# A change to a kernel

A Trainium2 kernel in raw Bass. Each change is traced through the code before it is run; then its result is given, and at the end why.

## The inputs

From the reference program:

~~~python
kernel_name = 'mk_sandwich_d1_jaxref_r8_afa092'
_drawn_inputs = setup_inputs
def setup_inputs(seed: int=0):
    np.random.seed(seed)
    _w = jnp.asarray
    def _L0_attn_setup():
        import jax, jax.numpy as jnp
        import numpy as np
        B, S, E, H = (4, 512, 128, 16)
        D = E // H
        def _phi(x):
            return jax.nn.elu(x) + 1.0
        key = jax.random.key(seed)
        k1, k2, k3 = jax.random.split(key, 3)
        x = jax.random.normal(k1, (B, S, E), dtype=jnp.float32)
        W_qkv = jax.random.normal(k2, (E, 3 * E), dtype=jnp.float32) * E ** (-0.5)
        b_qkv = jnp.zeros((3 * E,), dtype=jnp.float32)
        W_proj = jax.random.normal(k3, (E, E), dtype=jnp.float32) * E ** (-0.5)
        b_proj = jnp.zeros((E,), dtype=jnp.float32)
        return {'x': x, 'W_qkv': W_qkv, 'b_qkv': b_qkv, 'W_proj': W_proj, 'b_proj': b_proj}
    _L0_attn_in = _L0_attn_setup()
    def _L0_ffn_setup():
        import jax, jax.numpy as jnp
        import numpy as np
        EPS = 1e-05
        LN_EPS = 1e-05
        NUM_EXPERTS = 8
        TOP_K = 2
        HIDDEN = 128
        INTER = 256
        def _swiglu(x, wg, wu, wd):
            return jax.nn.silu(x @ wg) * (x @ wu) @ wd
        key = jax.random.key(seed)
        ks = jax.random.split(key, 10)
        B, S, H, I, E = (8, 512, HIDDEN, INTER, NUM_EXPERTS)
        std_h = 1.0 / np.sqrt(H)
        std_i = 1.0 / np.sqrt(I)
        return {'x': jax.random.normal(ks[0], (B, S, H), dtype=jnp.float32), 'ln_scale': jnp.ones((H,), dtype=jnp.float32), 'ln_bias': jnp.zeros((H,), dtype=jnp.float32), 'gate_w': jax.random.normal(ks[1], (E, H), dtype=jnp.float32) * 0.01, 'Wg': jax.random.normal(ks[2], (E, H, I), dtype=jnp.float32) * std_h, 'Wu': jax.random.normal(ks[3], (E, H, I), dtype=jnp.float32) * std_h, 'Wd': jax.random.normal(ks[4], (E, I, H), dtype=jnp.float32) * std_i, 'sWg': jax.random.normal(ks[5], (H, I), dtype=jnp.float32) * std_h, 'sWu': jax.random.normal(ks[6], (H, I), dtype=jnp.float32) * std_h, 'sWd': jax.random.normal(ks[7], (I, H), dtype=jnp.float32) * std_i}
    _L0_ffn_in = _L0_ffn_setup()
    _d = {'L0_attn_x': _L0_attn_in['x'], 'L0_attn_W_qkv': _L0_attn_in['W_qkv'], 'L0_attn_b_qkv': _L0_attn_in['b_qkv'], 'L0_attn_W_proj': _L0_attn_in['W_proj'], 'L0_attn_b_proj': _L0_attn_in['b_proj'], 'L0_ffn_ln_scale': _L0_ffn_in['ln_scale'], 'L0_ffn_ln_bias': _L0_ffn_in['ln_bias'], 'L0_ffn_gate_w': _L0_ffn_in['gate_w'], 'L0_ffn_Wg': _L0_ffn_in['Wg'], 'L0_ffn_Wu': _L0_ffn_in['Wu'], 'L0_ffn_Wd': _L0_ffn_in['Wd'], 'L0_ffn_sWg': _L0_ffn_in['sWg'], 'L0_ffn_sWu': _L0_ffn_in['sWu'], 'L0_ffn_sWd': _L0_ffn_in['sWd']}
    _x0 = _d['L0_attn_x']
    _d['L0_attn_x'] = jax.random.normal(jax.random.fold_in(jax.random.key(seed), 1), (8, 1024, 128), dtype=_x0.dtype)
    del _x0
    return _d
def setup_inputs(seed=0):
    import zlib
    import numpy as np
    out = dict(_drawn_inputs(seed))
    spreads = {'L0_attn_b_qkv': (0.0, 0.1),
     'L0_attn_b_proj': (0.0, 0.1),
     'L0_ffn_ln_scale': (1.0, 0.2),
     'L0_ffn_ln_bias': (0.0, 0.1)}
    factors = {}
    for name, (base, spread) in spreads.items():
        noise = np.random.default_rng([zlib.crc32(name.encode()), seed]).standard_normal(out[name].shape)
        drawn = base * np.exp(spread * noise) if base else spread * noise
        out[name] = jnp.asarray(drawn.astype(out[name].dtype))
    for name, factor in factors.items():
        out[name] = (out[name] * factor).astype(out[name].dtype)
    return out
~~~

## The kernel

This version passes the check below. Parts that the changes do not touch are left out, as marked.

~~~python
import concourse.bass as bass
from concourse import mybir
from contextlib import ExitStack
P = 128
E = 128
B, S = 8, 1024
NT = S // P
HEADS, D = 16, 8
INTER = 256
IC = INTER // P
NE = 8
TOK = B * S
W = 2 * P
CAP = TOK + W
ROW = E + 16
UNITS = 2 * TOK // W + NE
SLOTS = NE * CAP + NE * W
# ... lines 18 to 29 stand in the diff
LN_EPS = 1e-5
EPS = 1e-5
SHIFT = 17
X_STATS_AT = (16, 18, 19, 21, 22, 24, 25, 27)
# ... lines 34 to 51 left out
KEEP = 2 * NT * E + NT
def program(nc, x, w_qkv, b_qkv, w_proj, b_proj, ln_scale, ln_bias, gate_w, wg, wu, wd, swg, swu, swd, out):
    f32, f32r, bf16, i32 = mybir.dt.float32, mybir.dt.float32r, mybir.dt.bfloat16, mybir.dt.int32
    ALU, ACT, AX = mybir.AluOpType, mybir.ActivationFunctionType, mybir.AxisListType
    ds = bass.ds
    x_v = x.rearrange("b (p t) f -> b p (t f)", t=NT)
    out_v = out.rearrange("b (p t) f -> b p (t f)", t=NT)
    wgu_dram = nc.dram_tensor("wgu_dram", (NE, P, 2, 2 * INTER), f32, kind="Internal").ap()
    slots_dram = nc.dram_tensor("slots_dram", (SLOTS, ROW), f32, kind="Internal").ap()
# ... lines 61 to 63 left out
    with ctx:
        def sb(name, shape, dt=f32):
            return ctx.enter_context(nc.sbuf_tensor(name, shape, dt))
        def pb(name):
            return ctx.enter_context(nc.psum_tensor(name, [P, 512], f32))
        def sem(name):
            return ctx.enter_context(nc.semaphore(name))
# ... lines 71 to 99 left out
        keep = sb("keep", [P, B, KEEP])
# ... lines 101 to 106 left out
        q_e = sb("q_e", [P, 2, 512])
# ... lines 108 to 120 left out
        sum_r, gap_r, mean_r, var_r = (sb(f"{i}_r", [P, 2 * NT]) for i in ("sum", "gap", "mean", "var"))
        ve_a, nt_a, r_a = (sb(f"{i}_a", [P, NT]) for i in ("ve", "nt", "r"))
# ... lines 123 to 125 left out
        ve = sb("ve", [P, 2 * NT])
# ... lines 127 to 142 left out
        esum = sb("esum", [P, NT])
        den = sb("den", [P, NT])
        wden = sb("wden", [P, NT])
        pos = sb("pos", [P, NT, NE])
        slot_f = sb("slot_f", [P, 2 * NT])
# ... lines 148 to 157 stand in the diff
        cnt = sb("cnt", [P, NE])
        tl_i = sb("tl_i", [P, NE], i32)
        tl_s = sb("tl_s", [P, NE], i32)
        tl = sb("tl", [P, NE])
# ... lines 162 to 164 left out
        past = sb("past", [P, UNITS, NE])
        pk_sum = sb("pk_sum", [P, UNITS])
        pk_i = sb("pk_i", [P, UNITS], i32)
        unit_row = sb("unit_row", [P, UNITS], i32)
        unit_e = sb("unit_e", [P, 2 + UNITS])
        unit_ei = sb("unit_ei", [P, UNITS], i32)
        own_terms = sb("own_terms", [P, GROUPS, QU])
        own_f = sb("own_f", [P, GROUPS])
        own_i = sb("own_i", [P, GROUPS], i32)
        before_i = sb("before_i", [P, GROUPS], i32)
        unit_pack = sb("unit_pack", [P, GROUPS], i32)
        unit_ef = sb("unit_ef", [P, UNITS])
        unit_w = sb("unit_w", [P, UNITS], i32)
        pad_f = sb("pad_f", [P, NE])
# ... lines 179 to 185 stand in the diff
        bank_g = [pb("bank_g0"), pb("bank_g1")]
        bank_h = [pb("bank_h0"), pb("bank_h1")]
        ring = [bank_g[0], bank_h[0], bank_g[1], bank_h[1]]
        w_loaded, sw_loaded, ew_loaded = sem("w_loaded"), sem("sw_loaded"), sem("ew_loaded")
# ... lines 190 to 199 left out
        gate_ps, up_ps, y_ps, xbT_ps = sem("gate_ps"), sem("up_ps"), sem("y_ps"), sem("xbT_ps")
        cnt_ps = sem("cnt_ps")
        sgate_ps, sup_ps, sy_ps = sem("sgate_ps"), sem("sup_ps"), sem("sy_ps")
        xnT_sb, q_exp, kv_exp, uT_sb, r_done = sem("xnT_sb"), sem("q_exp"), sem("kv_exp"), sem("uT_sb"), sem("r_done")
        xbT_hi = sem("xbT_hi")
# ... lines 205 to 211 stand in the diff
        dve = sem("dve")
        sp_passed = sem("sp_passed")
        dve_passed, pool_passed = sem("dve_passed"), sem("pool_passed")
        att_sb, pq_sb, pk_sb, kvm_sb = sem("att_sb"), sem("pq_sb"), sem("pk_sb"), sem("kvm_sb")
        x1_done = sem("x1_done")
        r_ready, oh_ready, slots_ready, rc_ready = sem("r_ready"), sem("oh_ready"), sem("slots_ready"), sem("rc_ready")
        hid_sb, xbT_lo, yi_sb = sem("hid_sb"), sem("xbT_lo"), sem("yi_sb")
        w_split = sem("w_split")
        shid_sb = sem("shid_sb")
        pads_ready, table_ready = sem("pads_ready"), sem("table_ready")
# ... lines 222 to 228 stand in the diff
        pair_sum, pair_read = sem("pair_sum"), sem("pair_read")
        def of(b, n, k=0):
            return b * n + k
        def is_int(b):
            return isinstance(b, int)
        def w_unit(i):
            return wgu[0][:, i % WSLOTS * 2:i % WSLOTS * 2 + 2, :]
        def pair(b):
            places = [wgu[1][:, i * NE // 2:(i + 1) * NE // 2, :].bitcast(f32).rearrange("p e n -> p (e n)") for i in range(2)]
            places += [hid_s[:, :, :, :].rearrange("p a c n -> p (a c n)"), pad_rows[:, :, :].rearrange("p e n -> p (e n)")[:, 0:2 * NT * E]]
            return places[b % SLOTS_C].rearrange("p (t c n) -> p t c n", c=2, n=E)
        def late(b):
            return is_int(b) and b >= B - LATE
        def uT_at(b):
            return xnT if is_int(b) and b == B - 1 else uT
        def kept(b, a, z):
            return keep[:, ds(b, 1), a:z].rearrange("p b n -> p (b n)")
        def schedule(step):
            for s in range(B + 2):
                step(s, s % 2)
        def has(b):
            return not is_int(b) or 0 <= b < B
        block = ctx.enter_context(nc.Block())
        @block.sync
        def _(sp):
            def load_x(b):
                if b >= 2:
                    sp.wait_ge(x_loaded[b % 2], 16 * (b // 2))
                sp.dma_start(kept(b, 0, NT * E), x_v[b, :, :]).then_inc(x_loaded[b % 2], 16)
# ... lines 258 to 265 left out
            sp.dma_start(swgu[:, 0:INTER], swg).then_inc(sw_loaded, 16)
            sp.dma_start(swgu[:, INTER:2 * INTER], swu).then_inc(sw_loaded, 16)
            sp.dma_start(swdn[:, :].rearrange("p (c n) -> p c n", c=IC), swd.rearrange("(c p) n -> p c n", p=P)).then_inc(sw_loaded, 16)
            for h in range(2):
                e = slice(h * NE // 2, (h + 1) * NE // 2)
                stage = gu_stage[:, h, :].rearrange("p (e n) -> p e n", e=NE // 2)
                sp.dma_start(stage[:, :, 0:INTER], wg[e, :, :].rearrange("e p n -> p e n")).then_inc(ew_loaded, 16)
                sp.dma_start(stage[:, :, INTER:2 * INTER], wu[e, :, :].rearrange("e p n -> p e n")).then_inc(ew_loaded, 16)
# ... lines 274 to 276 left out
            sp.dma_start(slots_dram[NE * CAP:SLOTS, :].rearrange("(p e) n -> p (e n)", p=P),
                         spare_rows.rearrange("p e n -> p (e n)")).then_inc(spare_in, 16)
            for b in range(2, B):
                if b == 4:
                    sp.wait_ge(spare_in, 16)
                if b == B - 2:
# ... lines 283 to 287 left out
            for e in range(NE):
                row = sp.value_load(pad_i[0:1, e:e + 1], min_val=0, max_val=NE * CAP - W)
                sp.dma_start(slots_dram[ds(row, W), :].rearrange("(p t) n -> p (t n)", t=TILES),
                             pad_rows[:, TILES * e:TILES * e + TILES, :].rearrange("p t n -> p (t n)")).then_inc(pads_in, 16)
            def load_weights(n, i):
                e = sp.value_load(unit_ei[0:1, ds(n, 1)], min_val=0, max_val=NE - 1)
                sp.dma_start(w_unit(i).bitcast(f32).rearrange("p a n -> p (a n)"),
                             wgu_dram[ds(e, 1), :, :, :].rearrange("e p a n -> p (e a n)")).then_inc(w_in[i % WSLOTS], 16)
# ... lines 296 to 302 stand in the diff
                load_weights(i, i)
            sp.wait_ge(pads_in, 16 * NE)
            for lane in lane_out:
                sp.wait_ge(lane, 16 * (2 * NT // LANES) * B)
            for i in range(QU):
                load_unit(i, i)
            with sp.Fori(0, GROUPS - 1) as j:
                for i in range(QU):
                    sp.wait_ge(up_ps, of(j, QU, i + 1))
                    sp.sem_inc(sp_passed, 1)
                    load_weights(j * QU + i + WSLOTS, i)
                    if i % HALF == 0:
                        sp.wait_ge(yi_sb, of(j, 2, i // HALF + 1))
                        sp.sem_inc(sp_passed, 1)
                    load_unit(j * QU + i + QU, i)
            for i in range(QU - WSLOTS):
                sp.wait_ge(up_ps, UNITS - QU + i + 1)
                load_weights(UNITS - QU + i + WSLOTS, i)
            def load_pair(b):
                if b >= SLOTS_C:
# ... lines 323 to 332 stand in the diff
            for b in range(SLOTS_C + 2):
                load_pair(b)
            for b in range(B):
                store(b)
                if b + SLOTS_C + 2 < B:
                    load_pair(b + SLOTS_C + 2)
            sp.wait_ge(stored, 16 * B)
        @block.gpsimd
        def _(pool):
# ... lines 342 to 360 left out
            for i in range(QU):
# ... lines 362 to 378 left out
            pool.sem_inc(spares, 1)
# ... lines 380 to 384 left out
            for stage, (hi, lo) in halves:
                g.tensor_tensor(lo, stage, hi.bitcast(f32), ALU.subtract).then_inc(w_split, 1)
            def scatter(k, par):
                pool.wait_ge(slots_ready, k + 1)
                for i in range(2 * NT):
                    t, c = divmod(i, 2)
                    if i % LANES == 0:
                        if k < B - 1 and (k or i):
                            for lane in lane_out:
                                pool.wait_ge(lane, 16 * (k * (2 * NT // LANES) + i // LANES))
                        pool.sem_inc(pool_passed, 1)
                    g.indirect_dma_start(slots_dram, bass.IndirectOffsetOnAxis(ap=slot_i[par][:, c * NT + t:c * NT + t + 1], axis=0),
                                         u_row[par][:, t, :], None).then_inc(lane_out[i % LANES], 16)
            for k in range(B):
                scatter(k, k % 2)
            def scatter_y(n_, i, half):
                h, k = i // HALF, i % HALF
                if k == 0:
                    pool.wait_ge(yi_sb, half)
                for t in range(TILES):
                    pool.wait_ge(y_sb, TILES * n_ + t + 1)
                    pool.sem_inc(pool_passed, 1)
                    at = TILES * k + t
                    g.indirect_dma_start(routed_dram, bass.IndirectOffsetOnAxis(ap=yi[:, h, at:at + 1], axis=0), yb[h][:, at, :], None).then_inc(y_out[h], 16)
# ... lines 409 to 427 stand in the diff
            pe.wait_ge(consts, 1)
            pe.wait_ge(setup_ps, 1)
            mm(bank_h[0][:, 0:NE], ones[:, :], gate_s[:, :], start=True, stop=True)
            mm(bank_h[0][:, NE:2 * NE], ln_bi_w[:, :], gate_t[:, :], start=True, stop=True).then_inc(setup_ps, 1)
            def attn(k, uses):
                pe.wait_ge(kvm_sb, of(k, 1, 1))
                pe.wait_ge(pq_sb, of(k, 2, 2))
                for i in uses:
# ... lines 436 to 439 left out
                    for h in range(2):
                        t = 2 * i + h
                        last = mm(bank_p[i % 2][:, 256 * h:256 * h + E + HEADS], pqT[:, t * P:(t + 1) * P], kvm[:, :], start=True, stop=True)
                    last.then_inc(attn_ps, 1)
            def transpose_xn(f):
                pe.wait_ge(xn_act, of(f, 1, 1))
                for i in range(2):
# ... lines 447 to 456 left out
                    for t in range(4 * i, 4 * i + 4):
                        last = nc.tensor.transpose(bank_t[i][:, (t % 4) * P:(t % 4 + 1) * P], xn[:, t, :], ident[:, :])
                    last.then_inc(xnT_ps, 1)
            def queries(f):
                for i in range(2):
# ... lines 462 to 465 left out
                    mm(bank_p[i][:, :], wqkv[:, 0:E], xnT[:, i * 512:(i + 1) * 512], start=False, stop=True).then_inc(q_ps, 1)
            def keys_values(f):
                for i in range(4):
# ... lines 469 to 472 left out
                    for h in range(2):
# ... lines 474 to 476 left out
                        last = mm(o, xnT[:, t * P:(t + 1) * P], wqkv[:, E:3 * E], start=False, stop=True)
                    last.then_inc(kv_ps, 1)
                for t in range(NT):
                    if t % 2 == 0:
                        pe.wait_ge(pk_sb, of(f, 4, t // 2 + 1))
                    last = mm(bank_t[0][:, 0:E + 1], pk[:, t, :], v1[:, t, :], start=t == 0, stop=t == NT - 1)
                last.then_inc(sum_ps, 1)
            def shared(m, par, stage):
# ... lines 485 to 487 left out
                first = is_int(m) and m == 0 and half == 0
                def gate_up(c, which):
                    bank = ring[(k + 2 * c + which) % 4]
                    last = mm(bank[:, :], swgu[:, which * INTER + c * P:which * INTER + (c + 1) * P], uT_at(m)[:, half * 512:(half + 1) * 512], start=True, stop=True)
                    last.then_inc(sup_ps if which else sgate_ps, 1)
# ... lines 493 to 506 left out
                if stage in (4, 6):
                    pe.wait_ge(shid_sb, of(m, 4, 2 * half + 2))
                    for t in range(4):
                        for c in range(IC):
                            last = mm(ring[k % 4][:, t * P:(t + 1) * P], hid_s[:, half, c, t * P:(t + 1) * P], swdn[:, c * E:(c + 1) * E], start=c == 0, stop=c == IC - 1)
                    last.then_inc(sy_ps, 1)
            def transpose_u(k, par, uses):
                for i in uses:
# ... lines 515 to 517 left out
                    for t in range(4 * i, 4 * i + 4):
                        last = nc.tensor.transpose(bank_t[1 - i][:, (t % 4) * P:(t % 4 + 1) * P], u_row[par][:, t, 0:E], ident[:, :])
                    last.then_inc(uT_ps, 1)
            def logits(k):
                for t in range(NT):
                    if t % 4 == 0:
                        pe.wait_ge(uT_sb, of(k, 2, t // 4 + 1))
                    last = mm(bank_t[1][:, t * NE:(t + 1) * NE], uT_at(k)[:, t * P:(t + 1) * P], gate_c[:, :], start=True, stop=True)
                last.then_inc(logit_ps, 1)
            def ranks(m):
# ... lines 528 to 533 left out
                mm(o[:, 64:128], ones_bf[:, 0:P], total_bf[:, :].unsqueeze(1).to_broadcast([P, NT, NE]), start=False, stop=True).then_inc(rank_ps, 1)
# ... lines 535 to 559 left out
            def late_stages(a, z):
                for i in range(a, z):
                    shared(B - LATE + i // STAGES, (B - LATE + i // STAGES) % 2, i % STAGES)
                    if i == COUNT_AT:
                        pe.wait_ge(oh_ready, B + 1)
                        mm(bank_t[0][:, 0:NE], ones_bf[:, 0:P], total_bf[:, :], start=True, stop=True).then_inc(cnt_ps, 1)
# ... lines 566 to 572 left out
            pe.wait_ge(sy_sb, 2 * B)
# ... lines 574 to 576 left out
            def load_pack(j):
                pe.reg_load(pack_reg, unit_pack[0:1, ds(j, 1)])
            def group_experts():
                at = {i: 3 * (i if i >= 0 else QU + 2 + i) for i in range(-2, QU)}
                number = pe.snap(pack_reg, min_val=0, max_val=(1 << 3 * (QU + 2)) - 1)
# ... lines 582 to 628 stand in the diff
            A = nc.scalar.activation
            def xnT_of(f):
                for i in range(2):
                    act.wait_ge(xnT_ps, of(f, 2, i + 1))
                    A(xnT[:, i * 512:(i + 1) * 512], bank_t[i][:, :], ACT.Copy).then_inc(xnT_sb, 1)
            def exps(f):
                for i in range(2):
                    act.wait_ge(q_ps, of(f, 2, i + 1))
                    A(q_e[:, i, :], bank_p[i][:, :], ACT.Exp, bias=minus1[:, 0:1]).then_inc(q_exp, 1)
                for i in range(4):
                    act.wait_ge(kv_ps, of(f, 4, i + 1))
                    o = bank_p[i % 2][:, :].rearrange("p (h n) -> p h n", h=2)
                    A(v1[:, 2 * i:2 * i + 2, 0:E], o[:, :, E:2 * E], ACT.Copy)
                    A(k_e[:, i % 2, :, :], o[:, :, 0:E], ACT.Exp, bias=minus1[:, 0:1]).then_inc(kv_exp, 1)
            def silu_of(n_, i):
                act.wait_ge(gate_ps, n_ + 1)
                A(act_g[:, i, :], bank_g[i][:, :], ACT.Silu).then_inc(silu, 1)
            def u_of(k, par):
                act.wait_ge(norm_done, of(k, 1, 3))
                for t in range(NT // 2, NT):
                    ins = A(u_row[par][:, t, 0:E], kept(k, t * E, (t + 1) * E), ACT.Identity, bias=nb_r[par][:, t:t + 1], scale=r_r[par][:, NT + t:NT + t + 1])
                ins.then_inc(u_act, 1)
            def xn_of(f, par):
                act.wait_ge(norm_done, of(f, 1, 1))
                for t in range(NT):
                    ins = A(xn[:, t, :], kept(f, t * E, (t + 1) * E), ACT.Identity, bias=nb_r[par][:, NT + t:NT + t + 1], scale=r_r[par][:, 2 * NT + t:2 * NT + t + 1])
                ins.then_inc(xn_act, 1)
            def router_exp(m):
                act.wait_ge(r_ready, of(m, 1, 1))
                A(r_exp[:, :, :], r_in[:, :, :], ACT.Exp).then_inc(r_done, 1)
            def uT_of(k, i):
                act.wait_ge(uT_ps, of(k, 2, i + 1))
                A(uT_at(k)[:, i * 512:(i + 1) * 512], bank_t[1 - i][:, :], ACT.Copy).then_inc(uT_sb, 1)
            def step(s, par):
# ... lines 663 to 667 left out
                if is_int(s) and s == B:
# ... lines 669 to 672 left out
                if is_int(k) and k == B - 1:
# ... lines 674 to 689 left out
            def shared(m, par, stage):
                half = 1 if stage in (3, 5, 6) else 0
                k = par * 2 + half
                if stage in (0, 2, 3, 5):
                    c = 1 if stage in (2, 5) else 0
                    act.wait_ge(sgate_ps, of(m, 4, 2 * half + c + 1))
                    if not (is_int(m) and m == 0 and half == 0):
                        act.wait_ge(shid_sb, of(m, 4, 2 * half + c - 1))
                    A(act_s[:, c, :], ring[(k + 2 * c) % 4][:, :], ACT.Silu).then_inc(ssilu, 1)
                if stage in (4, 6):
                    act.wait_ge(sy_ps, of(m, 2, half + 1))
                    A(kept(m, (NT + 4 * half) * E, (NT + 4 * half + 4) * E), ring[k % 4][:, :], ACT.Copy).then_inc(sy_sb, 1)
            def late_stages(a, z):
                for i in range(a, z):
                    shared(B - LATE + i // STAGES, (B - LATE + i // STAGES) % 2, i % STAGES)
            act.wait_ge(setup_ps, 3)
            xn_of(0, 0)
            xnT_of(0)
# ... lines 708 to 714 stand in the diff
                if not first and k == 0:
                    act.wait_ge(y_out[h], j * 16 * NT)
                for t in range(TILES):
                    at = TILES * k + t
# ... lines 719 to 740 stand in the diff
                    for t in range(act_tiles):
                        y = kept(first + h, (NT + t) * E, (NT + t + 1) * E)
                        at = slice(h * NT + t, h * NT + t + 1)
                        ins = A(y, y, ACT.Identity, bias=shift[:, g % 2, at], scale=r_c[:, g % 2, at])
                    ins.then_inc(y_normed, 1)
        @block.vector
        def _(dv):
            v = nc.vector
            base, n = [0], [0]
            def inc(ins):
                n[0] += 1
                ins.then_inc(dve, 1)
                return n[0]
            def wait(k=None):
                dv.wait_ge(dve, base[0] + (n[0] if k is None else k))
# ... lines 756 to 758 left out
            def rsqrt(dst, var, t):
                k = inc(v.tensor_scalar(dst.bitcast(i32), var.bitcast(i32), -0.5, float(0x5f3759df), ALU.mult, ALU.add))
                yield
                for _ in range(3):
                    wait(k)
                    k = inc(v.tensor_tensor(t, dst, dst, ALU.mult))
                    yield
                    wait(k)
                    k = inc(v.scalar_tensor_tensor(out=t, in0=t, scalar=-0.5, in1=var, op0=ALU.mult, op1=ALU.mult))
                    yield
                    wait(k)
# ... lines 770 to 788 stand in the diff
                    if t < NT - 1:
                        yield
                return k
            def moments(st, mean2, sums, gap, var, eps, k):
                wait(k)
                inc(v.scalar_tensor_tensor(out=sums, in0=st[:, :, 2], scalar=eps, in1=st[:, :, 5], op0=ALU.add, op1=ALU.add))
                k = inc(v.tensor_tensor(gap, st[:, :, 1], st[:, :, 4], ALU.subtract))
                yield
                inc(v.tensor_tensor(mean2, st[:, :, 1], st[:, :, 4], ALU.add))
                wait(k)
                k = inc(v.scalar_tensor_tensor(out=gap, in0=gap, scalar=0.25, in1=gap, op0=ALU.mult, op1=ALU.mult))
                yield
                wait(k)
                k = inc(v.scalar_tensor_tensor(out=var, in0=sums, scalar=1.0 / E, in1=gap, op0=ALU.mult, op1=ALU.add))
                yield
                wait(k)
# ... lines 805 to 808 left out
            def weights_setup():
                dv.wait_ge(consts, 1)
                dv.wait_ge(w_loaded, 16 * 7)
                inc(v.tensor_scalar(gate_s[:, :], gate_t[:, :], ln_sc[:, 0:1], None, ALU.mult))
                v.tensor_scalar(ln_bi_w[:, :], ones[:, :], ln_bi[:, 0:1], None, ALU.mult).then_inc(setup_ps, 1)
                c = inc(v.tensor_scalar(bias3[0:3, 0:2 * E], bias3[0:3, 0:2 * E], 1.0, None, ALU.add))
                yield
                for i in range(3):
# ... lines 817 to 820 left out
                    c = inc(v.scalar_tensor_tensor(out=bias_acc[0:3, :], in0=bias_part[0:3, :], scalar=ident[0:3, i:i + 1], in1=bias_acc[0:3, :], op0=ALU.mult, op1=ALU.add))
                    yield
                    if i < 2:
                        c = inc(v.tensor_tensor(bias3[0:3, :], bias3[0:3, :], bias_part[0:3, :], ALU.subtract))
# ... lines 825 to 828 left out
                v.tensor_copy(gate_b[:, :], bank_h[0][:, NE:2 * NE])
                v.scalar_tensor_tensor(out=gate_c[:, :], in0=bank_h[0][:, 0:NE], scalar=-1.0 / E, in1=gate_s[:, :], op0=ALU.mult, op1=ALU.add).then_inc(setup_ps, 1)
                yield
            def phi(f):
                for i in range(2):
                    dv.wait_ge(q_exp, of(f, 2, i + 1))
                    v.scalar_tensor_tensor(out=pqT[:, i * 512:(i + 1) * 512], in0=q_e[:, i, :], scalar=1.0, in1=bank_p[i][:, :],
                                           op0=ALU.min, op1=ALU.max).then_inc(pq_sb, 1)
                    yield
                for i in range(4):
                    dv.wait_ge(kv_exp, of(f, 4, i + 1))
                    v.scalar_tensor_tensor(out=pk[:, 2 * i:2 * i + 2, :], in0=k_e[:, i % 2, :, :], scalar=1.0,
                                           in1=bank_p[i % 2][:, :].rearrange("p (h n) -> p h n", h=2)[:, :, 0:E],
# ... lines 842 to 844 left out
                v.tensor_tensor(kvm[:, 0:E].rearrange("p (h m) -> p h m", m=D), bank_t[0][:, 0:E].rearrange("p (h m) -> p h m", m=D),
                                head_mask[:, :].unsqueeze(2).to_broadcast([P, HEADS, D]), ALU.mult)
                v.tensor_scalar(kvm[:, E:E + HEADS], head_mask[:, :], bank_t[0][:, E:E + 1], None, ALU.mult).then_inc(kvm_sb, 1)
                yield
# ... lines 849 to 855 stand in the diff
                        count = of(m, 4, 2 * half + c + 1)
                        dv.wait_ge(ssilu, count)
                        dv.wait_ge(sup_ps, count)
                        if not (is_int(m) and m == 0):
                            dv.wait_ge(sy_ps, of(m, 2, half - 1))
                        v.tensor_tensor(hid_s[:, half, c, :], act_s[:, c, :], ring[(par * 2 + half + 2 * c + 1) % 4][:, :], ALU.mult).then_inc(shid_sb, 1)
                        yield
            def attention(f):
                for i in range(4):
                    dv.wait_ge(attn_ps, of(f, 4, i + 1))
                    a = bank_p[i % 2][:, :].rearrange("p (h n) -> p h n", h=2)
# ... lines 867 to 872 left out
                    for h in range(2):
                        last = v.tensor_tensor(att[:, 2 * i + h, :].rearrange("p (h m) -> p h m", m=D), a[:, h, 0:E].rearrange("p (h m) -> p h m", m=D),
                                               zr[:, i % 2, h, :].unsqueeze(2).to_broadcast([P, HEADS, D]), ALU.mult)
                    last.then_inc(att_sb, 1)
                    yield
                dv.wait_ge(att_sb, of(f, 4, 4))
            def residual(k, par):
                x1 = kept(k, 0, NT * E).rearrange("p (t n) -> p t n", n=E)
                for t in range(NT):
                    last = v.scalar_tensor_tensor(out=x1[:, t, :], in0=att[:, t, :], scalar=r_a[:, t:t + 1], in1=kept(k, t * E, (t + 1) * E), op0=ALU.mult, op1=ALU.add)
                    if t < NT - 1:
                        yield
                last.then_inc(x1_done, 1)
                v.scalar_tensor_tensor(out=kept(k, 2 * NT * E, KEEP), in0=mean_a[:, :], scalar=-0.5, in1=r_a[:, :], op0=ALU.mult, op1=ALU.mult)
                yield
                dv.wait_ge(x1_done, of(k, 1, 1))
                dv.sem_inc(dve_passed, 1)
                yield from tile_stats(lambda t: x1[:, t, :], lambda t: st_r[par][:, t, :])
            def x_stats(g, par):
                dv.wait_ge(x_loaded[par], (g - par) * 8 + 16)
                dv.sem_inc(dve_passed, 1)
                yield from tile_stats(lambda t: kept(g, t * E, (t + 1) * E), lambda t: st_r[par][:, NT + t, :])
                yield
            def norms(k, g, par):
# ... lines 897 to 908 left out
                if k is not None and (not is_int(k) or k >= 2):
                    for lane in lane_out:
                        dv.wait_ge(lane, 16 * (2 * NT // LANES) * (k - 1))
                    dv.sem_inc(dve_passed, 1)
                v.scalar_tensor_tensor(out=nb_r[par][:, a:z], in0=mean_r[:, a:z], scalar=-0.5, in1=r_r[par][:, NT + a:NT + z], op0=ALU.mult, op1=ALU.mult).then_inc(norm_done, 1)
                yield
            def u_rows(k, par):
# ... lines 916 to 920 left out
                dv.sem_inc(dve_passed, 1)
                for t in range(NT // 2):
                    last = v.tensor_scalar(u_row[par][:, t, 0:E], kept(k, t * E, (t + 1) * E), r_r[par][:, NT + t:NT + t + 1], nb_r[par][:, t:t + 1], ALU.mult, ALU.add)
                    if t < NT // 2 - 1:
                        yield
                last.then_inc(u_dve, 1)
# ... lines 927 to 936 left out
            def router(m, par):
# ... lines 938 to 966 left out
                v.tensor_tensor(r_in[:, :, NE], m2[:, :], m1[:, :], ALU.subtract).then_inc(r_ready, 1)
# ... lines 968 to 988 left out
            def weights(m, par):
# ... lines 990 to 1004 left out
                v.scalar_tensor_tensor(out=u_row[par][:, :, E + 3], in0=r_exp[:, :, NE], scalar=-1.0, in1=wden[:, :], op0=ALU.add, op1=ALU.mult).then_inc(slots_ready, 1)
                yield
            def slots(m, par):
                dv.wait_ge(rank_ps, of(m, 1, 1))
                wait(total_at[0])
                v.tensor_tensor(pos[:, :, :], bank_t[1][:, 64:128].rearrange("p (t e) -> p t e", e=NE), per_e(region[:, :]), ALU.add).then_inc(rank_read, 1)
# ... lines 1011 to 1098 left out
            def final_step(m, par):
# ... lines 1100 to 1111 left out
                dv.wait_ge(slots_ready, B)
# ... lines 1113 to 1120 left out
            def step(s, par):
                if is_int(s) and s == B:
                    final_step(s - 1, 1 - par)
                    return
                side = [(phi(s) if has(s) else nothing(), PHI_AT),
                        (x_first(1, 1) if is_int(s) and s == 0 else x_stats(s + 2, par) if has(s + 2) else nothing(), X_STATS_AT),
# ... lines 1127 to 1130 left out
                if is_int(s) and s == 0:
# ... lines 1132 to 1145 left out
                if i in SETUP_AT:
                    next(setup_strand, None)
            for _ in setup_strand:
                pass
# ... lines 1150 to 1159 stand in the diff
                c = inc(v.tensor_tensor(other[:, h, :].rearrange("p (u t) -> p u t", t=TILES), x_[:, :, E + 1].rearrange("p (u t) -> p u t", t=TILES), own, ALU.not_equal))
                yield
                wait(c)
                c = inc(v.tensor_tensor(yw[:, h, :], other[:, h, :], x_[:, :, E + 3], ALU.mult))
                yield
                wait(c)
                inc(v.tensor_tensor(yi[:, h, :], other[:, h, :], x_[:, :, E], ALU.add))
                c = inc(v.tensor_tensor(yw[:, h, :], yw[:, h, :], x_[:, :, E + 2], ALU.add))
                yield
                wait(c)
                dv.sem_inc(yi_sb, 1)
                yield
            def units(j, first, final):
                for i in range(QU):
# ... lines 1174 to 1186 stand in the diff
                base[0], n[0] = (j - 1) * (2 * 4) + start, 0
                units(j, False, False)
                assert n[0] == 2 * 4
            base[0], n[0] = start + (GROUPS - 2) * 2 * 4, 0
            units(GROUPS - 1, False, True)
# ... lines 1192 to 1213 stand in the diff
                dv.wait_ge(rc_ready, g + 1)
                for h in range(batches):
                    for t in range(act_tiles, NT):
                        y = kept(first + h, (NT + t) * E, (NT + t + 1) * E)
                        at = slice(h * NT + t, h * NT + t + 1)
                        inc(v.tensor_scalar(y, y, r_c[:, g % 2, at], shift[:, g % 2, at], ALU.mult, ALU.add))
            def c_add(g, k):
                first, batches, _ = C_GROUPS[g]
                for b in range(first, first + batches):
                    wait(k)
                    dv.wait_ge(y_normed, b + 1)
                    v.tensor_tensor(kept(b, 0, NT * E), kept(b, 0, NT * E), kept(b, NT * E, 2 * NT * E), ALU.add).then_inc(res_ready, 1)
                    yield
            normed = None
            for g in range(len(C_GROUPS)):
                for _ in c_stats(g):
# ... lines 1230 to 1236 stand in the diff
                for _ in add:
                    pass
                c_norm(g)
                normed = n[0]
            for _ in c_add(len(C_GROUPS) - 1, normed):
# ... lines 1242 to 1244 left out
def kernel(**inputs):
    import numpy as _np
    import concourse.bacc as _bacc
    from concourse import mybir as _mybir
    from concourse.bass_utils import run_bass_kernel_spmd as _run
# ... lines 1250 to 1255 left out
    args.append(nc.dram_tensor("out_dram", (B, S, E), _mybir.dt.float32, kind="ExternalOutput").ap())
# ... lines 1257 to 1259 left out
~~~

## The check

Each version is built for the chip and then run in the instruction-level simulator with its race detector on. The run must end, and the outputs must be finite and agree with the reference within bounds. A version can fail by a data race, a semaphore race, a deadlock, NaN or inf, wrong values, a read of memory that it has not written, or a refusal by the build. The simulator fills memory that was never written with NaN and refuses most reads of bytes that still belong to an earlier tile. The race detector takes semaphore waits and drains, with what follows from them, as order. Queue order serves between TensorE's matmuls and transposes, except in the row-tile case below; on another engine it does not order a compute instruction's write after an earlier compute instruction's read, whatever the distance. It also counts as data races, when nothing orders them, two engines on one PSUM bank and 32-partition quadrant, reads included; two matmuls from different row tiles of one tiling mode into one bank and quadrant; and two Pool instructions in which different Q7 cores both read or both write the same 16 partitions, the cores being counted from each operand's start partition. A wait on an engine's compute instruction covers its earlier compute instructions. Most reads of SBUF or PSUM bytes last written under another tensor's name are refused, padding included.

## Change 1, to the kernel above

~~~diff
--- before.py
+++ after.py
@@ -18,12 +18,11 @@
 PADS = 2 * (NE * W + NE * W)
 TILES = 2
 WSLOTS = 4
+XDEEP = 4
 SLOTS_C = 4
 LANES = 4
-PAIRS_FIRST = 4
-C_ADD_AT = (11, 12)
-POOL_ADDS = 6
-C_GROUPS = ((0, 2, 8), (2, 2, 8), (4, 2, 8), (6, 1, 5), (7, 1, 5))
+C_ADD_AT = (2, 5)
+C_GROUPS = ((0, 1, 8), (1, 2, 8), (3, 2, 8), (5, 2, 8), (7, 1, 4))
 QU = 8
 GROUPS = UNITS // QU
 HALF = QU // 2
@@ -148,10 +147,10 @@
         act_s = sb("act_s", [P, 2, 512])
         hid_s = sb("hid_s", [P, 2, 2, 512])
         act_g = act_s
-        hid = hid_s[:, 0, :, :]
+        hid = hid_s[:, :, :, :].rearrange("p a c n -> p (a c) n")
         xb = u_row
         yb = [att, pk]
-        xbT = [sb("xbT_hi", [P, 2, W], f32r), sb("xbT_lo", [P, 2, W], f32r)]
+        xbT = [sb("xbT_hi", [P, XDEEP, W], f32r), sb("xbT_lo", [P, XDEEP, W], f32r)]
         yi = sb("yi", [P, 2, NT], i32)
         other = sb("other", [P, 2, NT])
         yw = sb("yw", [P, 2, NT])
@@ -179,7 +178,6 @@
         pad_i = sb("pad_i", [P, NE], i32)
         shift = sb("shift", [P, 2, 2 * NT])
         st_c = sb("st_c", [P, 2 * NT, 6])
-        mv_c = sb("mv_c", [P, 2 * NT, 2])
         r_c = sb("r_c", [P, 2, 2 * NT])
         bank_t = [pb("bank_t0"), pb("bank_t1")]
         bank_p = [pb("bank_p0"), pb("bank_p1")]
@@ -205,7 +203,6 @@
         ssilu, sy_sb = sem("ssilu"), sem("sy_sb")
         silu, y_sb = sem("silu"), sem("y_sb")
         y_normed = sem("y_normed")
-        pool_added = sem("pool_added")
         norm_done = sem("norm_done")
         u_dve, u_act, xn_act = sem("u_dve"), sem("u_act"), sem("xn_act")
         logit_read, rank_read = sem("logit_read"), sem("rank_read")
@@ -222,7 +219,7 @@
         res_ready = sem("res_ready")
         lane_out = [sem("lane_out0"), sem("lane_out1"), sem("lane_out2"), sem("lane_out3")]
         pads_in = sem("pads_in")
-        xb_in = [sem("xb_in0"), sem("xb_in1")]
+        xb_in = [sem(f"xb_in{i}") for i in range(QU)]
         y_out = [sem("y_out0"), sem("y_out1")]
         stored = sem("stored")
         pair_in = [sem(f"pair_in{i}") for i in range(SLOTS_C)]
@@ -296,7 +293,7 @@
             def load_unit(n, i):
                 row = sp.value_load(unit_row[0:1, ds(n, 1)], min_val=0, max_val=SLOTS - W)
                 sp.dma_start(xb[i // HALF][:, TILES * (i % HALF):TILES * (i % HALF) + TILES, :],
-                             slots_dram[ds(row, W), :].rearrange("(p t) n -> p t n", t=TILES)).then_inc(xb_in[i // HALF], 16)
+                             slots_dram[ds(row, W), :].rearrange("(p t) n -> p t n", t=TILES)).then_inc(xb_in[i], 16)
             sp.wait_ge(table_ready, 1)
             sp.wait_ge(w_out, 32)
             for i in range(WSLOTS):
@@ -323,10 +320,7 @@
                     sp.wait_ge(pair_read, b - SLOTS_C + 1)
                 sp.dma_start(pair(b).rearrange("p t c n -> p (t c n)"), routed_v[b, :, :]).then_inc(pair_in[b % SLOTS_C], 16)
             def store(b):
-                if b < POOL_ADDS:
-                    sp.wait_ge(pool_added, b + 1)
-                else:
-                    sp.wait_ge(res_ready, b - POOL_ADDS + 1)
+                sp.wait_ge(res_ready, b + 1)
                 sp.dma_start(out_v[b, :, :], kept(b, 0, NT * E)).then_inc(stored, 16)
             for i in range(2):
                 sp.wait_ge(y_out[i], 16 * NT * GROUPS)
@@ -409,19 +403,6 @@
             with pool.Fori(0, GROUPS) as j:
                 for i in range(QU):
                     scatter_y(j * QU + i, i, j * 2 + (i // HALF + 1))
-            def add_pair(b):
-                pool.wait_ge(pair_in[b % SLOTS_C], 16 * (b // SLOTS_C + 1))
-                pool.sem_inc(pool_passed, 1)
-                g.tensor_tensor(pair(b)[:, :, 0, :], pair(b)[:, :, 0, :], pair(b)[:, :, 1, :], ALU.add).then_inc(pair_sum, 1)
-            def add_x1(b):
-                pool.wait_ge(y_normed, b + 1)
-                g.tensor_tensor(kept(b, 0, NT * E), kept(b, 0, NT * E), kept(b, NT * E, 2 * NT * E), ALU.add).then_inc(pool_added, 1)
-            for b in range(PAIRS_FIRST):
-                add_pair(b)
-            for b in range(POOL_ADDS):
-                if b + PAIRS_FIRST < B:
-                    add_pair(b + PAIRS_FIRST)
-                add_x1(b)
         @block.tensor
         def _(pe):
             mm = nc.tensor.matmul
@@ -582,47 +563,51 @@
                 return {i: ((number >> at[i]) & (NE - 1)).with_bounds(min_val=0, max_val=NE - 1) for i in at}
             def transpose_x(j, i):
                 k = i % QU
-                if k % HALF == 0:
-                    pe.wait_ge(xb_in[k // HALF], (j + i // QU) * 16 * HALF + 16 * HALF)
+                pe.wait_ge(xb_in[k], (j + i // QU) * 16 + 16)
                 for t in range(TILES):
                     last = nc.tensor.transpose(bank_t[i % 2][:, t * P:(t + 1) * P], xb[k // HALF][:, TILES * (k % HALF) + t, 0:E], ident[:, :])
                 last.then_inc(xbT_ps, 1)
-            def gate_up(j, n_, i):
+            def gate_up(j, n_, i, first):
                 pe.wait_ge(w_in[i % WSLOTS], j * (16 * QU // WSLOTS) + 16 * (i // WSLOTS) + 16)
-                pe.wait_ge(xbT_lo, n_ + 1)
-                for bank, which, done in ((bank_g, 0, gate_ps), (bank_p, 1, up_ps)):
+                for bank, which, done, read in ((bank_g, 0, gate_ps, silu), (bank_p, 1, up_ps, hid_sb)):
+                    if not first or i >= 2:
+                        pe.wait_ge(read, n_ - 1)
                     for c in range(IC):
                         for a, x_ in ((0, 0), (0, 1), (1, 0)):
-                            last = mm(bank[i % 2][:, c * W:(c + 1) * W], w_unit(i)[:, a, which * INTER + c * P:which * INTER + (c + 1) * P], xbT[x_][:, i % 2, :],
+                            last = mm(bank[i % 2][:, c * W:(c + 1) * W], w_unit(i)[:, a, which * INTER + c * P:which * INTER + (c + 1) * P], xbT[x_][:, i % XDEEP, :],
                                       start=a + x_ == 0, stop=a == 1)
                     last.then_inc(done, 1)
             def down(n_, i, e, first):
-                pe.wait_ge(hid_sb, n_ + 1)
                 if not first:
                     pe.wait_ge(y_sb, TILES * n_ - TILES)
                 for t in range(TILES):
                     for c in range(IC):
-                        last = mm(bank_h[i % 2][:, t * E:(t + 1) * E], hid[:, i % 2, c * W + t * P:c * W + (t + 1) * P],
+                        last = mm(bank_h[i % 2][:, t * E:(t + 1) * E], hid[:, i % XDEEP, c * W + t * P:c * W + (t + 1) * P],
                                   wdn[:, ds(e, 1), c * E:(c + 1) * E].rearrange("p e n -> p (e n)"), start=c == 0, stop=c == IC - 1)
                 last.then_inc(y_ps, 1)
             def group(j, first, final):
                 e = group_experts()
                 for i in range(QU):
                     n_ = j * QU + i
-                    if not (final and i == QU - 1):
-                        transpose_x(j, i + 1)
-                    gate_up(j, n_, i)
+                    pe.wait_ge(xbT_lo, n_ + 1)
+                    if not (final and i >= QU - 2):
+                        transpose_x(j, i + 2)
+                    gate_up(j, n_, i, first)
                     if i == PACK_AT and not final:
                         load_pack(j + 1)
-                    if not first or i >= 1:
-                        down(n_ - 1, (i - 1) % QU, e[i - 1], first and i < 3)
+                    if not first or i >= 2:
+                        down(n_ - 2, (i - 2) % QU, e[i - 2], first and i < 4)
                 return e
             load_pack(0)
             transpose_x(0, 0)
+            transpose_x(0, 1)
             group(0, True, False)
             with pe.Fori(1, GROUPS - 1) as j:
                 group(j, False, False)
             e = group(GROUPS - 1, False, True)
+            pe.wait_ge(hid_sb, UNITS - 1)
+            down(UNITS - 2, QU - 2, e[QU - 2], False)
+            pe.wait_ge(hid_sb, UNITS)
             down(UNITS - 1, QU - 1, e[QU - 1], False)
         @block.scalar
         def _(act):
@@ -708,7 +693,7 @@
             schedule(step)
             def x_hi(n_, i):
                 act.wait_ge(xbT_ps, n_ + 1)
-                A(xbT[0][:, i, :], bank_t[i][:, 0:W], ACT.Copy).then_inc(xbT_hi, 1)
+                A(xbT[0][:, i % XDEEP, :], bank_t[i % 2][:, 0:W], ACT.Copy).then_inc(xbT_hi, 1)
             def y_of(n_, i, j, first):
                 h, k = i // HALF, i % HALF
                 act.wait_ge(y_ps, n_ + 1)
@@ -719,22 +704,26 @@
                     A(yb[h][:, at, :], bank_h[i % 2][:, t * E:(t + 1) * E], ACT.Copy, scale=yw[:, h, at:at + 1]).then_inc(y_sb, 1)
             def unit(j, i, first, final):
                 n_ = j * QU + i
-                if not final:
-                    x_hi(n_ + 1, (i + 1) % 2)
+                if not (final and i >= QU - 2):
+                    x_hi(n_ + 2, i + 2)
                 silu_of(n_, i % 2)
-                if i:
-                    y_of(n_ - 1, i - 1, j, first)
+                if i >= 2:
+                    y_of(n_ - 2, i - 2, j, first)
                 elif not first:
-                    y_of(n_ - 1, QU - 1, j - 1, False)
+                    y_of(n_ - 2, QU - 2 + i, j - 1, is_int(j) and j == 1)
             x_hi(0, 0)
+            x_hi(1, 1)
             for i in range(QU):
                 unit(0, i, True, False)
-            with act.Fori(1, GROUPS - 1) as j:
+            for i in range(QU):
+                unit(1, i, False, False)
+            with act.Fori(2, GROUPS - 1) as j:
                 for i in range(QU):
                     unit(j, i, False, False)
             for i in range(QU):
-                unit(GROUPS - 1, i, False, i == QU - 1)
-            y_of(UNITS - 1, QU - 1, GROUPS - 1, False)
+                unit(GROUPS - 1, i, False, True)
+            for i in range(QU - 2, QU):
+                y_of(UNITS - QU + i, i, GROUPS - 1, False)
             for g, (first, batches, act_tiles) in enumerate(C_GROUPS):
                 act.wait_ge(rc_ready, g + 1)
                 for h in range(batches):
@@ -770,19 +759,6 @@
                     k = inc(v.scalar_tensor_tensor(out=dst, in0=t, scalar=1.5, in1=dst, op0=ALU.add, op1=ALU.mult))
                     yield
                 wait(k)
-            def stats(src, st, mv, ve, tiles=NT):
-                for t in range(tiles):
-                    k = inc(v.bn_stats(st[:, t, :], src(t)))
-                    yield
-                wait(k)
-                dv.sem_inc(dve_passed, 1)
-                for t in range(tiles):
-                    k = inc(v.bn_aggr(mv[:, t, :], st[:, t, :]))
-                    yield
-                wait(k)
-                k = inc(v.tensor_scalar(ve, mv[:, 0:tiles, 1], LN_EPS, None, ALU.add))
-                yield
-                wait(k)
             def tile_stats(src, st):
                 for t in range(NT):
                     k = inc(v.bn_stats(st(t), src(t)))
@@ -849,7 +825,7 @@
             def hidden(n_, i):
                 dv.wait_ge(silu, n_ + 1)
                 dv.wait_ge(up_ps, n_ + 1)
-                v.tensor_tensor(hid[:, i, :], act_g[:, i, :], bank_p[i][:, :], ALU.mult).then_inc(hid_sb, 1)
+                v.tensor_tensor(hid[:, i % XDEEP, :], act_g[:, i % 2, :], bank_p[i % 2][:, :], ALU.mult).then_inc(hid_sb, 1)
             def products(m, par):
                 for half in range(2):
                     for c in range(2):
@@ -1150,10 +1126,11 @@
             schedule(step)
             def x_lo(n_, i):
                 dv.wait_ge(xbT_hi, n_ + 1)
-                v.tensor_tensor(xbT[1][:, i, :], bank_t[i][:, 0:W], xbT[0][:, i, :].bitcast(f32), ALU.subtract).then_inc(xbT_lo, 1)
+                v.tensor_tensor(xbT[1][:, i % XDEEP, :], bank_t[i % 2][:, 0:W], xbT[0][:, i % XDEEP, :].bitcast(f32), ALU.subtract).then_inc(xbT_lo, 1)
             def tails(j, h, first):
                 x_ = xb[h]
-                dv.wait_ge(xb_in[h], j * 16 * HALF + 16 * HALF)
+                for k in range(h * HALF, (h + 1) * HALF):
+                    dv.wait_ge(xb_in[k], j * 16 + 16)
                 if not first:
                     dv.wait_ge(y_out[h], j * 16 * NT)
                 own = unit_ef[:, ds(j * QU + h * HALF, HALF)].unsqueeze(2).to_broadcast([P, HALF, TILES])
@@ -1174,13 +1151,13 @@
                     n_ = j * QU + i
                     t = tails(j, i // HALF, first) if i % HALF == 0 else iter(())
                     next(t, None)
-                    if not (final and i == QU - 1):
-                        x_lo(n_ + 1, (i + 1) % 2)
+                    if not (final and i >= QU - 2):
+                        x_lo(n_ + 2, i + 2)
                     for _ in t:
                         pass
-                    hidden(n_, i % 2)
-            dv.wait_ge(xb_in[0], 16 * HALF)
+                    hidden(n_, i)
             x_lo(0, 0)
+            x_lo(1, 1)
             units(0, True, False)
             start = base[0] + n[0]
             with dv.Fori(1, GROUPS - 1) as j:
@@ -1192,22 +1169,28 @@
             def c_stats(g):
                 first, batches, _ = C_GROUPS[g]
                 for b in range(first, first + batches):
+                    dv.wait_ge(pair_in[b % SLOTS_C], 16 * (b // SLOTS_C + 1))
+                    v.tensor_tensor(pair(b)[:, :, 0, :], pair(b)[:, :, 0, :], pair(b)[:, :, 1, :], ALU.add).then_inc(pair_sum, 1)
                     dv.wait_ge(pair_sum, b + 1)
                     shared = kept(b, NT * E, 2 * NT * E).rearrange("p (t n) -> p t n", n=E)
                     v.tensor_tensor(shared, shared, pair(b)[:, :, 0, :], ALU.add).then_inc(pair_read, 1)
                 dv.wait_ge(pair_read, first + batches)
                 dv.sem_inc(dve_passed, 1)
-                yield from stats(lambda t: kept(first + t // NT, (NT + t % NT) * E, (NT + t % NT + 1) * E), st_c, mv_c, ve[:, 0:batches * NT], batches * NT)
+                n_t = batches * NT
+                for t in range(n_t):
+                    c = inc(v.bn_stats(st_c[:, t, :], kept(first + t // NT, (NT + t % NT) * E, (NT + t % NT + 1) * E)))
+                    yield
+                yield from moments(st_c[:, 0:n_t, :], mean_r[:, 0:n_t], sum_r[:, 0:n_t], gap_r[:, 0:n_t], ve[:, 0:n_t], E * LN_EPS, c)
             def c_scale(g):
                 first, batches, _ = C_GROUPS[g]
                 n_t = batches * NT
                 r, z = r_c[:, g % 2, 0:n_t], shift[:, g % 2, 0:n_t]
                 yield from rsqrt(r, ve[:, 0:n_t], nt_[:, 0:n_t])
-                c = inc(v.tensor_tensor(z, mv_c[:, 0:n_t, 0], r, ALU.mult))
+                c = inc(v.scalar_tensor_tensor(out=z, in0=mean_r[:, 0:n_t], scalar=-0.5, in1=r, op0=ALU.mult, op1=ALU.mult))
                 yield
                 wait(c)
                 z = z.rearrange("p (b t) -> p b t", b=batches)
-                v.tensor_tensor(z, keep[:, first:first + batches, 2 * NT * E:KEEP], z, ALU.subtract).then_inc(rc_ready, 1)
+                v.tensor_tensor(z, keep[:, first:first + batches, 2 * NT * E:KEEP], z, ALU.add).then_inc(rc_ready, 1)
                 yield
             def c_norm(g):
                 first, batches, act_tiles = C_GROUPS[g]
@@ -1230,7 +1213,7 @@
                     pass
                 if g >= 2:
                     dv.wait_ge(y_normed, C_GROUPS[g - 1][0])
-                add = c_add(g - 1, normed) if g and C_GROUPS[g - 1][0] >= POOL_ADDS else iter(())
+                add = c_add(g - 1, normed) if g else iter(())
                 for i, _ in enumerate(c_scale(g)):
                     if i in C_ADD_AT:
                         next(add, None)
~~~

### Trace

1. The diff, in order.
- Constants: `XDEEP = 4` is added. `PAIRS_FIRST` and `POOL_ADDS` go. `C_ADD_AT` and `C_GROUPS` change.
- Buffers: `hid` becomes four slots over all of `hid_s`, `xbT` gets four slots, and `mv_c` goes.
- Semaphores: `pool_added` goes, and `xb_in` becomes one per unit position.
- SP: `load_unit` increments `xb_in[i]`, and `store` waits only on `res_ready`.
- Pool: `add_pair` and `add_x1` are removed.
- PE: transposes run two units ahead and `down` two behind, with new waits inside `gate_up`.
- ACT: `x_hi` runs two ahead and `y_of` two behind. Group 1 is peeled.
- DVE: `x_lo` runs two ahead, `hidden` uses slot `i % XDEEP`, `tails` waits on four semaphores. Phase C does the pair sums and `moments`.

2. Constants. UNITS = 2*8192/256 + 8 = 72 and GROUPS = 9. Growth is 2 KiB for each `xbT` tensor, less 128 bytes for `mv_c`. The full total cannot be formed from the printed lines.

3. `xb_in`. Unit position k gets 16 per group. `transpose_x(j, i+2)` waits `xb_in[k] >= (j + (i+2)//8)*16 + 16`. For j=0, i=6 this is k=0, value 32, the second load into that place. SP issues it after `up_ps >= 1` and `yi_sb >= 1`. No second load of a position is issued before its earlier one was consumed, so the counts are unambiguous.

4. `bank_t`. Can the transpose of unit n+2 overwrite the bank of unit n while it is read? PE first waits `xbT_lo >= n_+1`, so `x_lo(n)` is done, and that waited `xbT_hi >= n+1`. Both readers have finished.

5. `xbT`. `x_hi(n+2)` writes slot (n+2)%4, last read by `gate_up(n-2)`. It waits `xbT_ps >= n+3`, and that transpose follows `gate_up(n-1)` on PE, whose matmuls complete in program order as the Trainium skill's TensorE page states. `x_lo(n-2)`, which also read the slot, is covered by `xbT_lo >= n+1`.

6. `bank_g` and `bank_p`. `gate_up(n)` waits `silu >= n-1` before the gate matmuls and `hid_sb >= n-1` before the up matmuls. Unit n-2 has therefore released each bank before it is rewritten. For n = 8 both values are 7, matching units 0 to 6.

7. `hid` and `down`. The removed wait `hid_sb >= n_+1` in `down` is replaced for unit n-2 by the `hid_sb >= n-1` of `gate_up(n)`, and the two tail calls have explicit waits of 71 and 72. `hidden(n)` overwrites slot n%4 after `up_ps >= n+1`. `down(n-4)` ran in PE unit n-2, earlier than that increment. The slot is free.

8. `bank_h`. `down(m)` waits `y_sb >= 2m-2`, so units through m-2 are copied out. `first and i < 4` skips it only for m = 0 and 1. ACT reaches `y_of(m-2)` in its unit m, which needs `gate_up(m)`, the transpose of m+2 and `down(m-2)`, all before PE's unit m+2. No cycle arises.

9. `act_g`. This is `act_s` with two slots, and its depth was not raised. `silu_of(n)` writes `act_g[n%2]` after only `act.wait_ge(gate_ps, n_ + 1)`. The previous reader of the slot is `hidden(n-2)` on DVE. What orders that read before the write?
- In the earlier version `down(n-2)` waited `hid_sb >= n-1` and preceded `gate_up(n)` on PE, so `gate_ps` carried the order.
- Now the wait on `hid_sb` sits in the second trip of the loop over `(bank_g, 0, gate_ps, silu), (bank_p, 1, up_ps, hid_sb)`. The gate matmuls and their `gate_ps` increment are issued before it.
- For n=2, PE waits `xbT_lo >= 3`, transposes unit 4, waits `silu >= 1`, runs the gate matmuls and raises `gate_ps` to 3. Only then does it wait `hid_sb >= 1`.

10. Other paths that could close it, for n=2. `xbT_lo >= 3` means `x_lo(2)`. DVE issues that in its unit 0, before the rest of `tails` and before `hidden(0)`, so it does not cover `hidden(0)`. ACT's `x_hi(4)` waits `xbT_ps >= 5`, and that transpose rests on the same `xbT_lo >= 3` plus DMA loads. ACT units 0 and 1 hold only `x_hi` and `silu_of`. `y_of(0)` comes after `silu_of(2)` in ACT's unit 2. No path from `hidden(0)` to `silu_of(2)` exists.

11. A middle trip, n=20. PE has passed `hid_sb >= 18` in `gate_up(19)`, covering hidden units through 17. `xbT_lo >= 21` covers `x_lo(20)`, issued just after `hidden(17)` and before `hidden(18)`. `y_of(17)` in ACT unit 19 reaches through hidden 17 as well. The read of `act_g[0]` by `hidden(18)` stays unordered with the write of `silu_of(20)`. The last unit, 71, has the same gap against `hidden(69)`: its `x_lo` was issued in DVE's unit 69, before that `hidden`.

12. `tails` and `yw`. ACT's `y_of` reads `yw` after `y_ps`, which follows `hid_sb`, which follows the tails on DVE. The overwrite waits `y_out[h] >= j*128`, eight scatters per half and group. At DVE unit 8j+4, `tails(j, 1)` needs `y_of(8j-1)`, in ACT's unit 8j+1, whose inputs DVE has already supplied. It can proceed.

13. Experts. `e[-2]` reads bits 24 to 26 and `e[-1]` bits 27 to 29. The lines that fill `before_i` are left out, so the content of the first cannot be confirmed; the 30-bit bound and the two leading places of `unit_e` agree with it.

14. Phase C. Pair sums are in place on DVE, followed by `pair_sum >= b+1` before they are read. `r_c` and `shift` slots are reused after `y_normed >= C_GROUPS[g-1][0]`, the batches through group g-2. `store(0)` needs `c_add(0)`, run during g=1, which needs pairs 1 and 2, already loaded. `store(1)` comes in g=2, before pair 7 is needed in g=4. The shift sign agrees: -0.5 times the doubled mean times r, then an add.

15. Weighing. Deadlock, semaphore counts and bank reuse close. The riskiest unclosed place is `act_g`: ACT's write for unit n and DVE's read for unit n-2 have no order between them, from unit 2 on. It is missing in every schedule, so a race detector working on semaphore order is expected to report it in the first group, before any numeric comparison matters. The forecast is a data race.

Verdict before the run: it fails with a data race (chance of passing: 5 in 100).

### Result

The version failed with a data race.

~~~text
RaceCondition: Single-core race (core 0)
WRITE(act_s) without proper synchronization with prior op READ(act_s) which is DVE instruction #1148, but this WRITE is only synchronized with DVE instructions through #1144.
Prior Instruction I-6441 : DVE TensorTensor wait:S[up_ps]>=1 out=[dt.float32@hid_s_set:[[2048, 128], [1, 512]]] in=[dt.float32@act_s_set:[[1024, 128], [1, 512]], dt.float32@bank_p0_set:[[512, 128], [1, 512]]] op=AluOpType.mult  update:S[hid_sb]++1
Current Instruction I-4132 : ACT Activation wait:S[gate_ps]>=3 out=[dt.float32@act_s_set:[[1024, 128], [1, 512]]] in=[dt.float32@bank_g0_set:[[512, 128], [1, 512]], 0, 1, 0] func=ActivationFunctionType.Silu  update:S[silu]++1
~~~

## Trying a fix

Step 9 found it: ACT's `gate_ps>=3` write is `silu_of(2)`, DVE's read at `up_ps>=1` is `hidden(0)` (#1148, covered only through #1144). The gate trip must wait on `hid_sb`; `down` and the up trip already rely on that count, so `gate_ps` again carries the order.

~~~diff
--- before.py
+++ after.py
@@ -570,5 +570,5 @@
             def gate_up(j, n_, i, first):
                 pe.wait_ge(w_in[i % WSLOTS], j * (16 * QU // WSLOTS) + 16 * (i // WSLOTS) + 16)
-                for bank, which, done, read in ((bank_g, 0, gate_ps, silu), (bank_p, 1, up_ps, hid_sb)):
+                for bank, which, done, read in ((bank_g, 0, gate_ps, hid_sb), (bank_p, 1, up_ps, hid_sb)):
                     if not first or i >= 2:
                         pe.wait_ge(read, n_ - 1)
~~~

Before raising `gate_ps` for unit n, PE now waits for `hidden(n-2)`, which itself waited for `silu_of(n-2)`. That frees both `act_g` and `bank_g`. `hidden(n-2)` needs earlier PE units, ACT's work through `silu_of(n-2)` and DVE tails whose inputs are already in flight, so no cycle appears. No space or count changes. The remaining risk is a later fault the first report hid, chiefly in phase C or in omitted expert-number lines. Chance of passing: 84 in 100.

The patched version passed the check.

The pass confirms that the `hid_sb` wait ahead of the gate matmuls orders the slot's reuse and that no other fault shows in the simulator; the patched version was not run on a chip. The patch cures the fault. It gives up the overlap of unit n's gate matmuls with `hidden(n-2)`, and the `hid_sb` wait of the up trip is now redundant. Four slots for `act_g` would be another place to mend.

## Why change 1 failed

The rule comes from the message and the check: on two engines, a write needs a semaphore path from the earlier read of the same bytes.

A chip is exposed as well: the Trainium skill's architecture overview calls unsynced concurrent access to the same memory a real hazard.

The trace in hindsight. Steps 9 and 10 decided it: they found the late `hid_sb` wait and excluded the other paths for n=2. Step 11's recount holds too: for n=20, `hid_sb >= 18` covers hidden through 17 only. The patched version's pass agrees with steps 3 to 8 and 14 in the simulator; of the lines they rest on, only the gate trip's wait changed, and `hid_sb >= n-1` implies the `silu >= n-1` of step 6. The pass also raises no objection to the left-out parts in step 2 (space total) and step 13 (content of `before_i`), neither of which carried the verdict.

To carry over. When a consumer stage is moved later in a software pipeline, list every buffer whose reuse its old wait ordered. For each one, check that a wait still orders the old reader before the next writer. It may stand ahead of the semaphore increment that releases the writer, or on the writer's own engine. With a deeper buffer, a wait made for an earlier unit may already cover the older reader.
